# A change to a kernel

A Trainium2 kernel in raw Bass. Each change is traced through the code before it is run; then its result is given, and at the end why.

## The inputs

The reference program's inputs, by name, type and shape:

~~~text
x: float32 [4, 512, 128]
ctx_1024: float32 [4, 32, 128]
mask_BxSxS2_bf1: bool [4, 512, 32]
mask_BxS2_bf1: bool [4, 32]
mask_BxS2_ff1: float32 [4, 32]
L0_xattn_qkv_w: float32 [384, 128]
L0_xattn_qkv_b: float32 [384]
L0_xattn_sa_out_w: float32 [128, 128]
L0_xattn_sa_out_b: float32 [128]
L0_xattn_in_proj_w: float32 [384, 128]
L0_xattn_in_proj_b: float32 [384]
L0_xattn_mha_out_w: float32 [128, 128]
L0_xattn_mha_out_b: float32 [128]
L0_xattn_lin1_w: float32 [512, 128]
L0_xattn_lin1_b: float32 [512]
L0_xattn_lin2_w: float32 [128, 512]
L0_xattn_lin2_b: float32 [128]
L0_xattn_ln1_g: float32 [128]
L0_xattn_ln1_b: float32 [128]
L0_xattn_ln2_g: float32 [128]
L0_xattn_ln2_b: float32 [128]
L0_xattn_ln3_g: float32 [128]
L0_xattn_ln3_b: float32 [128]
L0_ffn_w_switch: float32 [128, 8]
L0_ffn_b_switch: float32 [8]
L0_ffn_w1: float32 [8, 128, 512]
L0_ffn_b1: float32 [8, 512]
L0_ffn_w2: float32 [8, 512, 128]
L0_ffn_b2: float32 [8, 128]
L1_xattn_Wq: float32 [128, 128]
L1_xattn_Wkv: float32 [128, 256]
L1_xattn_Wo: float32 [128, 128]
L1_ffn_slot_query: float32 [1, 16, 128]
L1_ffn_d_Wq: float32 [128, 128]
L1_ffn_d_Wk: float32 [128, 128]
L1_ffn_d_Wv: float32 [128, 128]
L1_ffn_d_Wo: float32 [128, 128]
L1_ffn_d_bq: float32 [128]
L1_ffn_d_bk: float32 [128]
L1_ffn_d_bv: float32 [128]
L1_ffn_d_bo: float32 [128]
L1_ffn_c_Wq: float32 [128, 128]
L1_ffn_c_Wk: float32 [128, 128]
L1_ffn_c_Wv: float32 [128, 128]
L1_ffn_c_Wo: float32 [128, 128]
L1_ffn_c_bq: float32 [128]
L1_ffn_c_bk: float32 [128]
L1_ffn_c_bv: float32 [128]
L1_ffn_c_bo: float32 [128]
L1_ffn_e_ln_g: float32 [16, 128]
L1_ffn_e_ln_b: float32 [16, 128]
L1_ffn_e_W1: float32 [16, 128, 512]
L1_ffn_e_b1: float32 [16, 512]
L1_ffn_e_Wg: float32 [16, 128, 512]
L1_ffn_e_bg: float32 [16, 512]
L1_ffn_e_W2: float32 [16, 512, 128]
L1_ffn_e_b2: float32 [16, 128]
L2_xattn_Wq: float32 [64, 128]
L2_xattn_Wk: float32 [64, 128]
L2_xattn_Wv: float32 [64, 128]
L2_xattn_Wout: float32 [128, 64]
L2_ffn_w_g: float32 [128, 8]
L2_ffn_c_fc: float32 [8, 128, 512]
L2_ffn_c_proj: float32 [8, 512, 128]
L3_xattn_wq: float32 [128, 128]
L3_xattn_bq: float32 [128]
L3_xattn_wk: float32 [128, 128]
L3_xattn_bk: float32 [128]
L3_xattn_wv: float32 [128, 128]
L3_xattn_bv: float32 [128]
L3_xattn_wo: float32 [128, 128]
L3_xattn_bo: float32 [128]
L3_ffn_router_w: float32 [8, 128]
L3_ffn_w1: float32 [8, 128, 256]
L3_ffn_b1: float32 [8, 256]
L3_ffn_w2: float32 [8, 256, 128]
L3_ffn_b2: float32 [8, 128]
~~~

## The kernel

This version passes the check below. Parts that the changes do not touch are left out, as marked.

~~~python
from contextlib import ExitStack
import numpy as np
import concourse.bass as bass
from concourse import mybir
ALU = mybir.AluOpType
ACT = mybir.ActivationFunctionType
AX = mybir.AxisListType
F32 = mybir.dt.float32
BF16 = mybir.dt.bfloat16
F32R = mybir.dt.float32r
U8 = mybir.dt.uint8
U32 = mybir.dt.uint32
P = 128
B = 4
S = 512
D = 128
NK = 32
C = S // P
E = 8
SE = 16
SLOTS = 16
# ... lines 22 to 27 left out
ATT = {
# ... lines 29 to 55 left out
SEQ0 = [("stats", None, "x"), ("scale", "xn"), ("fuse",), ("turn", "xn", D, None, None), ("keys",), ("out", "L0so"),
# ... lines 57 to 60 left out
        ("stats", "out", "r"), ("scale", "x3"), ("gain",), ("stats", "x3", "x"), ("scale", "xn"),
        ("turn", "xn", D, None, None), ("router", "wr0"),
        ("count", "m0"), ("invert",)]
SEQ1 = [("stats", "m0", "x", "only"), ("turn", "x", D, None, None), *folded("L1"),
        ("stats", "out2", "x"), ("scale", "xn"), ("turn", "xn", D, None, "CB"), ("project", "Dk"), ("values",),
# ... lines 66 to 73 stand in the diff
LEAD = 6
BUSY_TURN = (4, 5, 5, 4)
NORM_X3 = 4
X3_SCALE = [q for q in SEQ0 if q[0] == "scale"].index(("scale", "x3"))
# ... lines 78 to 86 left out
ALL_TURNS = [q[1] for q in SEQ0 + SEQ1 + SEQ2 + SEQ3 if q[0] == "turn"]
MIX_TURN = {q[3:]: i for i, q in enumerate(ALL_TURNS) if q.startswith("mix")}
def tiles_of(k):
    return BY_TOKEN[ALL_TURNS[k][3:]] if ALL_TURNS[k].startswith("mix") else tuple(range(B))
def told(k):
# ... lines 92 to 108 stand in the diff
           ("L2q", 128), ("L2k", 64), ("L2v", 64),
           ("L3q", 128), ("L3k", 128), ("L3v", 128), ("L3o", 128),
           ("Dq", 128), ("Dk", 128), ("Dv", 128), ("Do", 128),
           ("CBq", 128), ("CBk", 128), ("CBv", 128), ("CBo", 128),
           ("wr0", 8), ("wr2", 8), ("wr3", 8)]
# ... lines 114 to 143 left out
SQ_AT, SQ_N = places(SQUARES)
# ... lines 145 to 178 left out
def build(nc, ins, out):
    ctx = ExitStack()
    with ctx:
        def sb(name, shape, dt=F32):
            return ctx.enter_context(nc.sbuf_tensor(name, shape, dt))
        def under(name, shape, dt=F32R):
# ... lines 185 to 191 left out
        xs = r_[:, :].rearrange("p (a d) -> p a d", d=D + 1)
# ... lines 193 to 195 left out
        xT = sb("xT", [P, B, S])
# ... lines 197 to 204 left out
        wout2 = sb("wout2", [64, D])
# ... lines 206 to 233 left out
        for n in ("L0", "CB"):
            a = ATT[n]
            KB[n] = by_b(kv[:, 0:B * a["R"]])
            KR[n] = by_b(kr[:, 0:B * a["R"]])
# ... lines 238 to 245 stand in the diff
        rz = sb("rz", [P, S])
# ... lines 247 to 254 left out
        kts = sb("kts", [P, B * NK])
        rep = sb("rep", [P, B, P])
        vr = sb("vr", [P, B, D])
# ... lines 258 to 264 stand in the diff
        kf_t = xT[:, 0, 0:2 * B * NK]
        madd_t = sb("madd_t", [P, B, C, NK])
        madd2 = sb("madd2", [P, B, NK])
        m3c = sb("m3c", [P, B])
        m3r = sb("m3r", [P, B, NK], F32R)
        row0_r = sb("row0_r", [P, 1], F32R)
        neg = sb("neg", [P, NEG_N], F32R)
        lg = sb("lg", [P, B * C, E])
# ... lines 273 to 276 left out
        oh = sb("oh", [P, 2 * B * C, E], BF16)
        tri = sb("tri", [P, P], BF16)
        ones = sb("ones", [P, P], BF16)
        negmean = sb("negmean", [P, B * C])
# ... lines 281 to 301 left out
        pair = rep[:, 0:2, :].rearrange("p a (h s) -> p (a h) s", s=SLOTS)
# ... lines 303 to 326 left out
        tok_d = {"m2": nc.dram_tensor("tok2", (E * CAP2, D + 1), F32, kind="Internal").ap()}
        res_d = {"m0": nc.dram_tensor("res0", (B * S, D), F32, kind="Internal").ap(),
                 "m2": nc.dram_tensor("res2", (2 * B * S, D), F32, kind="Internal").ap()}
        ps = [ctx.enter_context(nc.psum_tensor(f"ps{i}", [P, 512], F32)) for i in range(8)]
# ... lines 331 to 356 left out
        var_ready, rstd_ready = tile_sems("var_ready"), tile_sems("rstd_ready")
# ... lines 358 to 361 left out
        out_mm = sem("out_mm")
# ... lines 363 to 367 left out
        f_mm, f_sb, f_exp = sem("f_mm"), sem("f_sb"), sem("f_exp")
# ... lines 369 to 372 left out
        centred = sem("centred")
        dq_mm, qblk_ready, dv_mm, dv_sb, da_mm, att_ready = (
            sem(n) for n in ("dq_mm", "qblk_ready", "dv_mm", "dv_sb", "da_mm", "att_ready"))
        dmax, dnorm, dp_mm, dp_sb = (tile_sems(n) for n in ("dmax", "dnorm", "dp_mm", "dp_sb"))
        nm_ready, tok_act = sem("nm_ready"), sem("tok_act")
# ... lines 378 to 382 left out
        def W(name):
            return sq[:, slice(*SQ_AT[name])]
# ... lines 385 to 389 left out
        def K(name):
            return con[:, slice(*CON_AT[name])]
        ident = K("ident")
        def bc(ap, shape, axes):
            for i in axes:
                ap = ap.unsqueeze(i)
            return ap.to_broadcast(shape)
        units0 = {"m0": 0, "whole": 4 * E, "m2": 4 * E + C * (B - 1)}
        done0 = {"m0": 0, "whole": E, "m2": E + B - 1}
        cols = lambda c: slice(P * c, P * c + P)
        KV = {"L0": 0, "CB": 1, "L3": 2}
        vf_t = {"L1": rep[:, :, :].rearrange("p b (c h k) -> p b c h k", c=2, h=2),
# ... lines 402 to 419 left out
        for a in PLACED.values():
# ... lines 421 to 424 left out
            a["gb"] = a["nb"] * a["eg"]
# ... lines 426 to 431 stand in the diff
            return big[:, 2:4, t, :].rearrange("p g (c n) -> p g c n", c=C)[:, :, c, :]
# ... lines 433 to 447 left out
        def _(sp):
# ... lines 449 to 455 left out
            sp.dma_start(wout2[:, :], ins["wout2"]).then_inc(ld_w2, 16)
# ... lines 457 to 465 left out
            sp.dma_start(mask2[:, :, :], ins["mask2"].to_broadcast([P, B * NK]).rearrange("p (b k) -> p b k", b=B)).then_inc(ld_s, 16)
            sp.dma_start(mask3[:, :, :], ins["mask3"].to_broadcast([P, B * NK]).rearrange("p (b k) -> p b k", b=B)).then_inc(ld_s, 16)
# ... lines 468 to 529 left out
        def _(pe):
            mm = nc.tensor.matmul
            n = dict(turn=0, proj=0, smax=0, att=0, blk=0, g=0, h=0, normed=0, after_average=0, mix=0, raw=0)
# ... lines 533 to 539 stand in the diff
                mixes = src.startswith("mix")
                n["raw"] += src == "x"
                tok, raw_k = told(k), n["raw"]
                normed = None if n["after_average"] or mixes or src == "x" else n["normed"] - 1
                n["after_average"] = 0
                def stage(t):
# ... lines 546 to 553 left out
                    if normed is not None:
                        pe.wait_ge(tok_act, 4 * normed + t + 1)
# ... lines 556 to 562 left out
                        last = nc.tensor.transpose(ps[2 * t + (src == "xs")][:, cols(c)], from_, ident)
                    last.then_inc(turned, 1)
                return stage
            def project(name):
# ... lines 567 to 570 left out
                def stage(t):
                    pe.wait_ge(xT_ready, turns(k, t))
                    mm(ps[2 * t + 1][0:width, :], w, xT[:, t, :], start=True, stop=True).then_inc(proj_mm, 1)
# ... lines 574 to 590 left out
            def up(f):
                k, blk = n["turn"] - 1, n["blk"]
                n["blk"] += 1
                def stage(t):
                    if f == 0:
                        pe.wait_ge(xT_ready, turns(k, t))
                        pe.wait_ge(ld_w2, 32)
                    if f >= 2:
                        pe.wait_ge(blk_sb[t], blk - 1)
                    mm(ps[2 * t + 1 - f % 2][:, :], W("L0l1")[:, cols(f)], xT[:, t, :], start=True, stop=True).then_inc(blk_mm[t], 1)
# ... lines 601 to 603 left out
                def stage(t):
                    pe.wait_ge(blk_sb[t], blk)
                    for c in range(C):
                        for f in range(4):
                            last = mm(ps[2 * t + 1][:, cols(c)], big[:, f, t, cols(c)], W("L0l2")[:, cols(f)], start=f == 0, stop=f == 3)
                    last.then_inc(out_mm, 1)
# ... lines 610 to 636 left out
                def stage(t):
                    pe.wait_ge(s_max[t], smax)
                    for c in range(C):
                        last = nc.tensor.transpose(ps[2 * t][0:H, cols(c)], mx[:, C * t + c, 0:H], ident)
                    last.then_inc(m_turned, 1)
                n["att"] += 1
                return stage
            def prob(name, g0):
                a = ATT[name]
                RB, H, PD, m = (a[i] for i in ("RB", "H", "PD", "at_once"))
# ... lines 647 to 649 left out
                def stage(t):
# ... lines 651 to 656 left out
                    for g in range(g0, g0 + m):
                        mine = slice(rows * g, rows * (g + 1))
# ... lines 659 to 663 left out
            def mix(name):
# ... lines 665 to 670 left out
                mine = lambda j: K(name + "_of")[:, 32 * j % (hb * dh):32 * j % (hb * dh) + 32]
                def stage(t):
# ... lines 673 to 688 left out
                                  start=True, stop=True)
# ... lines 690 to 700 stand in the diff
                    last.then_inc(s_mm[t], 1)
# ... lines 702 to 704 left out
            def fout(name):
                k = n["turn"] - 1
                def stage(t):
                    pe.wait_ge(xT_ready, turns(k, t))
                    for i in range(ATT[name]["H"]):
                        for j in range(2):
                            half_ = slice(64 * j, 64 * j + 64)
                            w = VF[name].shape[2]
                            last = mm(ps[2 * t + j][:, w * i:w * (i + 1)], big[half_, 0, t, 256 + P * i:256 + P * (i + 1)], VF[name][half_, t, :],
                                      start=True, stop=True)
                    last.then_inc(out_mm, 1)
# ... lines 716 to 726 stand in the diff
                return stage
            def values():
                k = n["turn"] - 1
                def stage(t):
                    pe.wait_ge(xT_ready, turns(k, t))
                    for c in range(C):
                        last = mm(ps[2 * t][:, cols(c)], xT[:, t, cols(c)], W("Dv"), start=True, stop=True)
                    last.then_inc(dv_mm, 1)
                return stage
            def dscore(g):
# ... lines 737 to 746 left out
            def dturn():
                def stage(t):
                    for g in range(2):
                        pe.wait_ge(dnorm[t], g + 1)
                        for c in range(C):
                            last = nc.tensor.transpose(ps[2 * t + 1 - g][:, cols(c)], big[:, g, t, cols(c)], ident)
                        last.then_inc(dp_mm[t], 1)
                return stage
            def daverage():
                def stage(t):
                    pe.wait_ge(dp_sb[t], 2)
                    o = ps[2 * t][:, 0:2 * P]
                    for c in range(C):
                        last = mm(o, r[:, C * t + c, :], probs_T(t, c), start=c == 0, stop=c == C - 1)
                    last.then_inc(da_mm, 1)
# ... lines 762 to 764 left out
            def count(name):
# ... lines 766 to 788 left out
            def fuse():
                def stage(t):
                    if t == 0:
                        pe.wait_ge(ld_vo, 16)
                        pe.wait_ge(ld_c, 32)
                        mm(ps[7][:, 0:D], W("L0v"), W("L0so"), start=True, stop=True)
                        mm(ps[7][:, D:2 * D], V("L0bv").to_broadcast([P, P]), W("L0so"), start=True, stop=True).then_inc(fuse_mm, 1)
                return stage
            def keys():
                def stage(t):
                    if t == 0:
                        pe.wait_ge(ld_w, 16)
                        pe.wait_ge(fused, 2)
                        prepare("L0", keys_in)
                return stage
            def sum_fetched():
                def stage(t):
                    pe.wait_ge(back[t], 16 * 2)
                    for c in range(C):
                        for q in range(2):
                            last = mm(ps[2 * t][:, cols(c)], diagonal(B * C * q + C * t + c), yg[:, t, q, c, :], start=q == 0, stop=q == 1)
                    last.then_inc(out_mm, 1)
                return stage
            make = dict(sum=sum_fetched, turn=turn, project=project, fuse=fuse, keys=keys, out=out_tokens, up=up, down=down, score=score, maxima=maxima, prob=prob,
                        mix=mix, fscore=fscore, fsoft=fsoft, fout=fout, router=router, values=values, dscore=dscore, dturn=dturn,
                        daverage=daverage, count=count, invert=invert, scale=scale)
            def prepare(name, keys):
# ... lines 816 to 820 left out
                mm(ps[kb_][0:a["PD"], 0:B * a["nk"]], W(name + "k"), keys, start=True, stop=True).then_inc(k_mm, 1)
# ... lines 822 to 831 left out
            def fold_weights():
                for i, (w, m) in enumerate((("L1k", P), ("L1v", P), ("L2k", 64), ("L2v", 64))):
                    last = mm(ps[0][0:m, cols(i)], W(w), keys_in, start=True, stop=True)
                last.then_inc(f_mm, 1)
                pe.wait_ge(f_sb, 1)
                pe.wait_ge(centred, 1)
                low, high = slice(0, 64), slice(64, P)
                mm(ps[1][:, cols(0)], W("L1q")[low, :], kf_t[low, cols(0)], start=True, stop=True)
                mm(ps[5][:, cols(0)], W("L1q")[high, :], kf_t[high, cols(0)], start=True, stop=True)
                mm(ps[1][:, cols(1)], W("L2q")[low, :], kf_t[low, cols(1)], start=True, stop=True)
                mm(ps[5][:, P:P + E], rz[:, 0:P], W("wr2"), start=True, stop=True).then_inc(f_mm, 1)
            def fold_values():
# ... lines 844 to 850 stand in the diff
                for c in range(nb):
                    mm(ps[1][:, 0:(nb + 1) * E], ones[:, :], bc(oh[:, c, :], [P, nb + 1, E], [1]), start=c == 0, stop=False)
# ... lines 853 to 928 left out
                        last = nc.tensor.transpose(ps[b // 4][:, cols(b % 4)], xg[:, g % 2, b * (D + 1):b * (D + 1) + D] if name == "m2" else xg0[:, g * gb + b, :], ident)
# ... lines 930 to 1047 left out
            def slot_experts():
# ... lines 1049 to 1051 left out
                mm(ps[0][:, 0:D], attT[:, :], W("Do"), start=True, stop=True).then_inc(slot_mm, 1)
# ... lines 1053 to 1089 left out
            wavefront(make, SEQ0)
            placed("m0", 0, ld_m0, [])
            pe.wait_ge(gy_st[1], stores("m0", PLACED["m0"]["n"] // 2))
# ... lines 1093 to 1099 stand in the diff
            wavefront(make, SEQ3)
            mixture(w3, 256, ld_m3, b2_blocks)
        @block.scalar
        def _(act):
            A = nc.scalar.activation
            n = dict(turn=0, proj=0, blk=0, h=0, moe=0, norm=0, scale=0, smax=0)
            def turn(src, width, affine, fold):
                k = n["turn"]
                n["turn"] += 1
                def stage(t):
# ... lines 1110 to 1112 left out
                    if affine:
                        A(xT[:, t, :], ps[2 * t][:, :], ACT.Identity, bias=V("b" + affine), scale=V("g" + affine)).then_inc(xT_ready, 1)
                    elif src == "soft":
                        A(big[:, 0, t, 256:256 + P * width], ps[2 * t][:, 0:P * width], ACT.Identity).then_inc(xT_ready, 1)
                    elif src == "xs":
                        A(xT[:, t, :], ps[2 * t + 1][:, :], ACT.Identity).then_inc(xT_ready, 1)
                        A(qTR[:, t, :], ps[2 * t + 1][:, :], ACT.Identity).then_inc(x_high, 1)
                    else:
                        A(xT[:, t, :], ps[2 * t][:, :], ACT.Identity).then_inc(xT_ready, 1)
# ... lines 1122 to 1128 left out
                def stage(t):
                    act.wait_ge(proj_mm, 4 * k + t + 1)
                    A(qT[:, t, :], ps[2 * t + 1][:, :], ACT.Identity, bias=V(bias) if bias else 0.0).then_inc(proj_ready, 1)
                    if name in ("L0q", "CBq", "L3q"):
                        A(qR[:, t, :], ps[2 * t + 1][:, :], ACT.Identity,
                          bias=V(bias) if bias else 0.0).then_inc(qR_ready, 1)
# ... lines 1135 to 1147 left out
                return stage
            def fsoft(name):
# ... lines 1150 to 1156 stand in the diff
                        last = A(mine, mine, ACT.Exp, scale=rstd[:, c:c + 1])
                    last.then_inc(f_exp, 1)
                return stage
            def counted(name, u=None):
                n["smax"] += 1
            def up(f):
                blk = n["blk"]
                n["blk"] += 1
                def stage(t):
                    act.wait_ge(blk_mm[t], blk + 1)
                    A(big[:, f, t, :], ps[2 * t + 1 - f % 2][:, :], ACT.Relu, bias=V("L0bl1", f)).then_inc(blk_sb[t], 1)
                return stage
            def dscore(g):
                blk = n["blk"]
                n["blk"] += 1
                def stage(t):
                    act.wait_ge(dmax[t], g + 1)
                    A(big[:, g, t, :], ps[2 * t + 1 - g][:, :], ACT.Exp, bias=dm[:, t, g:g + 1],
                      scale=ATT["CB"]["scale"], accum_out=dsum[:, t, g:g + 1]).then_inc(blk_sb[t], 1)
                return stage
            def dturn():
                def stage(t):
                    for g in range(2):
                        act.wait_ge(dp_mm[t], g + 1)
                        A(big[:, 2 + g, t, :], ps[2 * t + 1 - g][:, :], ACT.Identity).then_inc(dp_sb[t], 1)
                return stage
            def stats(added, dst, raw=None):
                n["norm"] += 1
                return None
            def scale(where):
                k, norm = n["scale"], n["norm"]
# ... lines 1188 to 1190 left out
                def stage(t):
                    act.wait_ge(nm_ready, 4 * k + t + 1)
                    for c in range(C * t + (C - ACT_SHARE if where == "xn" else 0), C * t + C):
                        last = A(dst[:, c, 0:D], src[:, c, :], ACT.Identity, bias=negmean[:, c:c + 1], scale=rstd[:, c:c + 1])
                    last.then_inc(tok_act, 1)
                return stage
            def router(name):
# ... lines 1198 to 1207 left out
            def keys():
                def stage(t):
                    if t == B - 1:
                        round_keys("L0")
# ... lines 1212 to 1251 left out
                def stage(t):
                    for f in range(2):
                        mix_unit(0, t, f)
# ... lines 1255 to 1278 left out
            A(eu, uu, ACT.Silu).then_inc(e_silu, 1)
# ... lines 1280 to 1286 stand in the diff
            whole_expert(ACT.Gelu, (B - 1,))
            wavefront(make, SEQ3)
# ... lines 1289 to 1291 left out
        def _(dve):
# ... lines 1293 to 1295 left out
            def link(i):
                n["chain"] += 1
                i.then_inc(dve_chain, 1)
                dve.wait_ge(dve_chain, n["chain"])
            def chunks(t):
                return slice(C * t, C * t + C)
            def stats(added, dst, raw=None):
                n["norm"] += 1
                n["raw"] += bool(raw)
                fold, out_k, raw_k = n["fold"], n["out"], n["raw"]
# ... lines 1306 to 1308 left out
                def stage(t):
                    tt = chunks(t)
                    def summed(i):
                        if not raw:
                            link(i)
                            return
                        i.then_inc(sum_ready, 1)
                        dve.wait_ge(sum_ready, 4 * raw_k + t - 3)
                    if fold:
                        dve.wait_ge(res_ready, 4 * (fold - 1) + t + 1)
                    if added == "out":
                        dve.wait_ge(out_mm, 4 * out_k + t + 1)
# ... lines 1321 to 1325 left out
                    elif added == "out2":
                        dve.wait_ge(out_mm, 4 * out_k + t + 1)
                        for j in range(2):
                            mine = slice(C * t + 2 * j, C * t + 2 * j + 2)
# ... lines 1330 to 1336 left out
                    elif added == "m2":
                        dve.wait_ge(out_mm, 4 * out_k + t + 1)
# ... lines 1339 to 1348 left out
                    i.then_inc(var_ready[t], 1)
                return stage
            def scale(where):
                k = n["norm"]
                src = r if where == "xn" and k in (2, 3) else x
                dst = {"xn": xn}.get(where)
# ... lines 1355 to 1361 stand in the diff
                    i.then_inc(tok_ready, 1)
                return stage
            def turn(src, width, affine, fold):
# ... lines 1365 to 1367 left out
            def score(name, u):
                a = ATT[name]
                R, H, cpu = (a[i] for i in ("R", "H", "cpu"))
                n["smax"] += 1
                smax = n["smax"]
                def stage(t):
                    dve.wait_ge(s_mm[t], smax)
                    c0 = C * t + u * cpu
                    src = ps[2 * t + u % 2][:, 0:cpu * R].rearrange("p (c h k) -> p c h k", c=cpu, h=H)
                    v.tensor_reduce(mx[:, c0:c0 + cpu, 0:H], src, AX.X, ALU.max).then_inc(s_max[t], 1)
                return stage
            def maxima(name):
                H, att = ATT[name]["H"], n["att"]
                n["att"] += 1
                def stage(t):
                    dve.wait_ge(m_turned, 4 * att + t + 1)
                    v.tensor_copy(mT[0:H, t, :], ps[2 * t][0:H, :]).then_inc(mT_ready, 1)
                return stage
            def fscore(name):
                n["smax"] += 1
# ... lines 1388 to 1394 stand in the diff
                    link(v.tensor_reduce(top, soft(name, t), AX.X, ALU.max))
                    v.tensor_tensor(soft(name, t), soft(name, t), bc(top, [P, C, H, NK], [3]), ALU.subtract).then_inc(s_max[t], 1)
                return stage
            def fsoft(name):
                f, H = n["soft"], ATT[name]["H"]
                n["soft"] += 1
                def stage(t):
                    dve.wait_ge(f_exp, 4 * f + t + 1)
                    total = rs[:, chunks(t), 0:H]
                    link(v.tensor_reduce(total, soft(name, t), AX.X, ALU.add))
                    link(v.reciprocal(total, total))
                    v.tensor_tensor(soft(name, t), soft(name, t), bc(total, [P, C, H, NK], [3]), ALU.mult).then_inc(tok_ready, 1)
                return stage
            def mix(name):
# ... lines 1409 to 1411 left out
                G, hb, dh, H = (ATT[name][i] for i in ("G", "hb", "dh", "H"))
                turn_k = told(MIX_TURN[name])
                def by_token(t):
                    if name == "L0":
                        dve.wait_ge(res_ready, 4 * (fold - 1) + t + 1)
                    for j in range(2):
                        dve.wait_ge((z_mm, av_mm)[j], 4 * k + t + 1)
                        mine = slice(C * t + 2 * j, C * t + 2 * j + 2)
                        both = ps[2 * t + j][:, 0:2 * G * (hb * dh + hb)].rearrange("p (a n) -> p a n", a=2 * G)
# ... lines 1421 to 1426 left out
                def stage(t):
# ... lines 1428 to 1434 left out
                    dve.wait_ge(av_mm, 4 * att + t + 1)
# ... lines 1436 to 1441 stand in the diff
                    dve.wait_ge(lg_mm, 4 * k + t + 1)
                    s_ = ps[2 * t + 1][:, 0:C * E].rearrange("p (c e) -> p c e", e=E)
# ... lines 1444 to 1454 stand in the diff
                    dve.wait_ge(dv_mm, t + 1)
                    v.tensor_copy(r[:, chunks(t), :], ps[2 * t][:, :].rearrange("p (c d) -> p c d", c=C)).then_inc(dv_sb, 1)
                return stage
            def dscore(g):
                blk = dblk0 + g
                def stage(t):
                    dve.wait_ge(blk_mm[t], blk + 1)
                    link(v.tensor_reduce(dm[:, t, g:g + 1], ps[2 * t + 1 - g][:, :], AX.X, ALU.max))
                    v.tensor_scalar(dm[:, t, g:g + 1], dm[:, t, g:g + 1], -ATT["CB"]["scale"], None, ALU.mult).then_inc(dmax[t], 1)
                return stage
            dblk0 = sum(banks_used(q) for q in SEQ0 + SEQ1)
            def normed():
                def stage(t):
                    for g in range(2):
                        dve.wait_ge(blk_sb[t], dblk0 + g + 1)
                        link(v.reciprocal(drs[:, t, g:g + 1], dsum[:, t, g:g + 1]))
                        v.tensor_scalar(big[:, g, t, :], big[:, g, t, :], drs[:, t, g:g + 1], None, ALU.mult).then_inc(dnorm[t], 1)
                return stage
            def daverage():
# ... lines 1474 to 1483 left out
            def first_largest(src, dst, kk):
                m = kk.stop - kk.start
                link(v.tensor_reduce(gm[:, kk], src, AX.X, ALU.max))
                link(v.tensor_tensor(gt[:, kk, :], src, bc(gm[:, kk], [P, m, E], [2]), ALU.is_equal))
                link(v.tensor_tensor(gt[:, kk, :], gt[:, kk, :], bc(K("first"), [P, m, E], [1]), ALU.mult))
                link(v.tensor_reduce(gs[:, kk], gt[:, kk, :], AX.X, ALU.max))
                v.tensor_tensor(dst, gt[:, kk, :], bc(gs[:, kk], [P, m, E], [2]), ALU.is_equal).then_inc(oh_ready, 1)
# ... lines 1491 to 1499 left out
            def count(name):
                k = 0 if name == "m0" else 1
                def stage(t):
                    dve.wait_ge(cum_mm, 4 * k + t + 1)
                    counted = ps[2 * t][:, 0:C * E].rearrange("p (c e) -> p c e", e=E)
# ... lines 1505 to 1522 left out
            def prepared(name):
# ... lines 1524 to 1536 left out
                RB, PD = a["RB"], a["PD"]
# ... lines 1538 to 1544 left out
            def fuse():
                def stage(t):
                    if t == 0:
                        dve.wait_ge(fuse_mm, 1)
                        v.tensor_tensor(W("L0v"), ps[7][:, 0:D], ident, ALU.add).then_inc(fused, 1)
                        dve.wait_ge(ld_r0, 16)
                        v.tensor_tensor(ROW("so_b"), ROW("so_b"), ps[7][:, D:2 * D], ALU.add).then_inc(fused, 1)
                return stage
            def keys():
                def stage(t):
                    if t == 0:
                        dve.wait_ge(ld_r, 32)
                        prepared("L0")
                return stage
            def heads():
# ... lines 1560 to 1567 left out
            def up(f):
                if f != 1:
                    return None
                def stage(t):
                    if t == 0:
                        dve.wait_ge(ld_w2, 32)
                        at = SQ_AT["L1q"][0]
                        both = sq[:, at:at + 2 * (SQ_AT["L2q"][0] - at)].rearrange("p (i n) -> p i n", i=2)[:, :, 0:D]
                        v.tensor_scalar(rz[:, 0:P], ident, -1.0 / D, None, ALU.add)
                        link(v.tensor_reduce(gm[:, 0:2], both, AX.X, ALU.add))
                        link(v.tensor_scalar(gm[:, 0:2], gm[:, 0:2], 1.0 / D, None, ALU.mult))
# ... lines 1579 to 1585 stand in the diff
                part = lambda i, m: ps[0][0:m, cols(i)].rearrange("p (b k) -> p b k", b=B)
                v.tensor_copy(kf_t[:, cols(0)], ps[0][:, cols(0)])
                v.tensor_copy(kf_t[0:64, cols(1)], ps[0][0:64, cols(2)])
                for c in range(2):
                    v.tensor_tensor(vf_t["L1"][:, :, c, :, :], bc(part(1, P), [P, B, 2, NK], [2]),
                                    bc(K("L1_dim"), [P, B, 2, NK], [1, 3]), ALU.mult)
                v.tensor_copy(vf_t["L2"], bc(part(3, 64), [64, B, C, NK], [2])).then_inc(f_sb, 1)
            def folded_keys():
                dve.wait_ge(f_mm, 2)
                for h in range(2):
# ... lines 1596 to 1608 stand in the diff
                dve.wait_ge(dq_mm, 1)
                link(v.tensor_scalar(dqT[:, :], ps[2][:, 0:SLOTS], V("Dbq"), None, ALU.add))
                v.tensor_tensor(qblk[:, :, :], bc(dqT[:, :], [P, SE, SLOTS], [1]), bc(K("CB_dim"), [P, SE, SLOTS], [2]),
# ... lines 1612 to 1630 left out
            def whole_low_of(t):
# ... lines 1632 to 1634 left out
                v.tensor_tensor(whole_low[:, t % 2, :], xT[:, t, :], qTR[:, t, :].bitcast(F32), ALU.subtract).then_inc(low_ready, 1)
            def whole_out(t):
                dve.wait_ge(gy_mm, done0["last"] + 1 if t == B - 1 else done0["whole"] + t + 1)
                v.tensor_copy(whole_y[:, chunks(t), :], ps[6 + t % 2][:, :].rearrange("p (c d) -> p c d", c=C)).then_inc(gy_sb, 1)
# ... lines 1639 to 1750 left out
            dve.wait_ge(slot_mm, 5)
# ... lines 1752 to 1762 stand in the diff
            whole_low_of(0)
# ... lines 1764 to 1815 left out
        def _(pool):
            g_ = nc.gpsimd
# ... lines 1818 to 1820 left out
            def link(i):
                n["chain"] += 1
                i.then_inc(pool_chain, 1)
                pool.wait_ge(pool_chain, n["chain"])
            def rstd_of(rows, t, width, done):
                tt = slice(C * t, C * t + width)
                link(g_.tensor_scalar(rstd[0:rows, tt], mv[0:rows, tt, 1], EPS, None, ALU.add))
                g_.tensor_tensor(rstd[0:rows, tt], rstd[0:rows, tt], half[0:rows, 0:width], ALU.pow).then_inc(done, 1)
            def stats(added, dst, raw=None):
                n["norm"] += 1
                k = n["norm"]
                def stage(t):
                    pool.wait_ge(var_ready[t], k)
# ... lines 1834 to 1847 stand in the diff
                n["turn"] += 1
                normed = n["scale"] - 1
                if not fold:
                    return None
                def stage(t):
                    pool.wait_ge(tok_ready, 4 * k + t + 1)
                    pool.wait_ge(tok_act, 4 * normed + t + 1)
                    tt = slice(C * t, C * t + C)
# ... lines 1856 to 1869 left out
            def up(f):
# ... lines 1871 to 1874 left out
                def stage(t):
                    tt = slice(C * t, C * t + C)
                    g_.tensor_tensor(x[:, tt, :], x[:, tt, :], bc(ROW("b3"), [P, C, D], [1]), ALU.add).then_inc(b3_in, 1)
                return stage
            def maxima(name):
                if name not in ("CB", "L3"):
                    return None
                mix, w, width, loaded = ("m2", moe_w, 512, ld_m2) if name == "CB" else ("m3", w3, 256, ld_m3)
                def stage(t):
                    if t == 0:
                        pool.wait_ge(loaded, 32 * E)
                    if name == "L3" or t < 2:
                        for e in (2 * t, 2 * t + 1):
                            split_expert(mix, w, width, e)
# ... lines 1889 to 1897 left out
            def router(name):
# ... lines 1899 to 1901 left out
                def stage(t):
                    pool.wait_ge(x_high, B + t + 1)
                    g_.tensor_tensor(xnR[:, t, :], xT[:, t, :], qTR[:, t, :].bitcast(F32), ALU.subtract).then_inc(x_low, 1)
                return stage
            def count(name):
                def stage(t):
                    pool.wait_ge(oh_ready, t + 1)
                    tt = slice(C * t, C * t + C)
                    g_.tensor_tensor(named[:, tt, :, :], bc(oh[:, tt, :], [P, C, 2, E], [2]),
                                     bc(K("pair")[:, 2 * C * t:2 * C * t + 2 * C].rearrange("p (c j) -> p c j", j=2), [P, C, 2, E], [3]),
                                     ALU.mult).then_inc(named_ready, 1)
# ... lines 1913 to 1931 left out
                def stage(t):
                    if t == 0:
                        pool.wait_ge(cleared, 48)
                    pool.wait_ge(idx_ready, 4 * k + t + 1)
                    pool.wait_ge(tok_act, 4 * xs_scaled + t + 1)
                    for c in range(C * t, C * t + C):
                        send(name, c)
# ... lines 1939 to 1955 left out
            def values_by_heads(name):
# ... lines 1957 to 1971 left out
                g_.tensor_copy(VZ[name][:, :, :, a["hb"] * dh:], bc(sel, [P, nz, G, a["hb"]], [1, 1])).then_inc(kv_ready, 1)
# ... lines 1973 to 1975 left out
            def heads():
                fold = residual.pop()
                def stage(t):
                    if t == 0:
                        values_by_heads("L0")
                    fold(t)
# ... lines 1982 to 1984 left out
            def keys():
                def stage(t):
                    if t == 0:
                        keys_by_heads("L0")
                return stage
            make = dict(keys=keys, heads=heads, project=project, count=count, stats=stats, scale=scale, turn=turn, up=up, maxima=maxima, fscore=fscore, router=router)
# ... lines 1991 to 2000 left out
            g_.memset(zero[:, D:D + 1], SKIP).then_inc(zeroed, 1)
            g_.memset(attT[:, :], 0.0).then_inc(zeroed, 1)
            g_.memset(half[:, :], -0.5).then_inc(minus_half, 1)
# ... lines 2004 to 2011 left out
            g_.memset(hTm[:, :], 0.0).then_inc(slot_zero, 1)
# ... lines 2013 to 2015 left out
            g_.memset(uTm[:, :, :], 0.0).then_inc(slot_zero, 1)
            pool.wait_ge(slot_rows, 6)
            repeat("CB", oT[:, :, :])
# ... lines 2019 to 2025 stand in the diff
            pool.wait_ge(sent, SENT)
            by_heads("L3")
            deliver("m2", 1)
            wavefront(make, SEQ3)
# ... lines 2030 to 2094 left out
~~~

## The check

Each version is built for the chip and then run in the instruction-level simulator with its race detector on. The run must end, and the outputs must be finite and agree with the reference within bounds. A version can fail by a data race, a semaphore race, a deadlock, NaN or inf, wrong values, a read of memory that it has not written, or a refusal by the build. The simulator fills memory that was never written with NaN and refuses most reads of bytes that still belong to an earlier tile.

## Change 1, to the kernel above

~~~diff
--- before.py
+++ after.py
@@ -66,8 +66,8 @@
         ("dscore", 0), ("dscore", 1), ("dnorm",), ("dturn",), ("daverage",)]
 SEQ2 = [*attention("CB"), ("out", "CBo"),
         ("stats", "out", "x", "only"), ("turn", "x", D, None, None), *folded("L2"),
-        ("stats", "out2", "x", "also"), ("turn", "x", D, None, None), ("router", "wr2"), ("count", "m2"), ("place", "m2"), ("turn", "xs", D, None, None)]
-CHOICE = SEQ2.index(("router", "wr2"))
+        ("choose",), ("stats", "out2", "x", "also"), ("router", "wr2"), ("count", "m2"), ("turn", "xs", D, None, None)]
+CHOICE = SEQ2.index(("choose",))
 SEQ3 = [("sum",), ("stats", "m2", "x"), ("scale", "xn"), ("turn", "xn", D, None, "L3"), ("project", "L3q"), *attention("L3"),
         ("out", "L3o"), ("stats", "out", "x"), ("scale", "xn"), ("turn", "xn", D, None, None), ("router", "wr3"), ("gap",), ("first",)]
 AHEAD = 2 * B
@@ -92,17 +92,18 @@
     return sum(q not in ("x", "xs") for q in ALL_TURNS[:k])
 def turns(k, t):
     return sum(len(tiles_of(i)) for i in range(k)) + sum(i <= t for i in tiles_of(k))
-def wavefront(make, seq, late=None, rising=None):
-    stages = [make[name](*how) if name in make else None for name, *how in seq]
+def staged(make, seq):
+    return [make[name](*how) if name in make else None for name, *how in seq]
+def skewed(stages, seq, late=None):
     for step in range(len(stages) + B - 1):
         order = list(reversed(range(B)))
         if late and 0 <= step - B + 1 < len(seq) and seq[step - B + 1][0] == late:
             order = order[1:] + order[:1]
-        if rising and step >= rising:
-            order = list(range(B))
         for t in order:
             if 0 <= step - t < len(stages) and stages[step - t]:
                 stages[step - t](t)
+def wavefront(make, seq, late=None):
+    skewed(staged(make, seq), seq, late)
 SQUARES = [("L0v", 128), ("L0so", 128), ("L0q", 128), ("L0k", 128), ("L0mv", 128), ("L0o", 128),
            ("L0l1", 512), ("L0l2", 512),
            ("L1q", 128), ("L1k", 128), ("L1v", 128), ("L1o", 128),
@@ -238,8 +239,9 @@
             VZ[n] = kv[:, NL0:NL0 + B * (D + a["H"])].rearrange("p (b g n) -> p b g n", b=B, g=a["G"])
             VZ_AT[n] = lambda t: t
         KR["L3"] = kvR
-        KF = {n: sb("kf_" + n, [P, B, ATT[n]["R"]]) for n in ("L1", "L2")}
-        VF = {"L1": sb("vf_L1", [P, B, D]), "L2": sb("vf_L2", [P, B, 2 * D])}
+        KF = {"L1": sb("kf_L1", [P, B, ATT["L1"]["R"]]), "L2": sb("kf_L2", [P, B, NK + E])}
+        VF = {"L1": sb("vf_L1", [P, B, D]), "L2": sb("vf_L2", [P, B, 2 * D + 2 * E])}
+        vf_turned = xT[:, 1, :]
         n3 = len(BY_TOKEN["L3"])
         VZ["L3"] = VF["L1"][:, :, :].rearrange("p a b -> p (a b)")[:, 0:n3 * (D + 16)].rearrange("p (b g n) -> p b g n", b=n3, g=4)
         VZ_AT["L3"] = BY_TOKEN["L3"].index
@@ -258,7 +260,7 @@
         st = sb("st", [P, B * C, 6])
         mv = sb("mv", [P, B * C, 2])
         rstd = sb("rstd", [P, B * C])
-        half = sb("half", [P, C])
+        half = sb("half", [P, 2 * C])
         early = sb("early", [P, 1])
         mx = sb("mx", [P, B * C, 16])
         rs = sb("rs", [P, B * C, 16])
@@ -426,6 +428,9 @@
             a["pieces"] = 1 if a["cap"] <= 512 else 2
             a["N"] = a["cap"] // a["pieces"]
         done0["last"] = done0["m2"] + PLACED["m2"]["n"] * PLACED["m2"]["nb"]
+        PAIRED = sum(q[0] == "stats" for q in SEQ0 + SEQ1 + SEQ2)
+        def rstds(t, k):
+            return k - (t == 2 and k >= PAIRED)
         def soft(name, t):
             return big[:, 0, t, 0:C * ATT[name]["R"]].rearrange("p (c h k) -> p c h k", c=C, h=ATT[name]["H"])
         def probs_T(t, c):
@@ -533,7 +538,7 @@
             source = {"xn": xn, "xs": xs, "x": x}
             wq = {"L0q": W("L0q"), "Dk": W("Dk"), "CBq": W("CBq"), "L3q": W("L3q")}
             wout = {"L0so": W("L0v"), "L0o": W("L0o"), "CBo": W("CBo"), "L3o": W("L3o")}
-            wr = {k: W(k) for k in ("wr0", "wr2", "wr3")}
+            wr = {k: W(k) for k in ("wr0", "wr3")}
             def turn(src, width, affine, fold):
                 k = n["turn"]
                 n["turn"] += 1
@@ -690,11 +695,11 @@
                     last.then_inc(av_mm, 1)
                 return stage
             def fscore(name):
-                k, R = n["turn"] - 1, ATT[name]["R"]
+                k, R = n["turn"] - 1, KF[name].shape[2]
                 n["smax"] += 1
                 def stage(t):
                     pe.wait_ge(xT_ready, turns(k, t))
-                    pe.wait_ge(f_sb, 3)
+                    pe.wait_ge(f_sb, 5)
                     for q in range(C):
                         c = chunk_at(name, q)
                         last = mm(ps[2 * t + 1][:, R * q:R * (q + 1)], xT[:, t, cols(c)], KF[name][:, t, :], start=True, stop=True)
@@ -716,11 +721,11 @@
                 return stage
             def router(name):
                 k = n["turn"] - 1
-                n["normed"] += name == "wr2"
+                if name == "wr2":
+                    n["normed"] += 1
+                    return None
                 def stage(t):
                     pe.wait_ge(xT_ready, turns(k, t))
-                    if name == "wr2" and t == 0:
-                        pe.wait_ge(centred, 2)
                     for c in range(C):
                         last = mm(ps[2 * t + 1][:, c * E:(c + 1) * E], xT[:, t, cols(c)], wr[name], start=True, stop=True)
                     last.then_inc(lg_mm, 1)
@@ -844,7 +849,12 @@
                 for b in range(B):
                     mm(ps[3][:, cols(b)], vf_t["L1"][:, b, :, :, :].rearrange("p c h k -> p (c h k)"), W("L1o"), start=True, stop=True)
                 for b in range(B):
-                    last = mm(ps[4][:, cols(b)], vf_t["L2"][:, b, :, :].rearrange("p c k -> p (c k)"), wout2[:, :], start=True, stop=True)
+                    mm(ps[4][:, cols(b)], vf_t["L2"][:, b, :, :].rearrange("p c k -> p (c k)"), wout2[:, :], start=True, stop=True)
+                mm(ps[5][:, :], wout2[:, :], vf_t["L2"].rearrange("p b c k -> p (b c k)"), start=True, stop=True).then_inc(f_mm, 1)
+                pe.wait_ge(centred, 2)
+                pe.wait_ge(f_sb, 3)
+                for b in range(B):
+                    last = mm(ps[2][:, E * b:E * b + E], vf_turned[:, cols(b)], W("wr2"), start=True, stop=True)
                 last.then_inc(f_mm, 1)
             def count_second():
                 nb = B * C
@@ -1093,7 +1103,12 @@
             keep_busy(ps[2], BUSY - 4)
             wavefront(make, SEQ1)
             slot_experts()
-            wavefront(make, SEQ2, None, CHOICE)
+            stages = staged(make, SEQ2)
+            skewed(stages[:CHOICE], SEQ2)
+            *_, counted, rows_turned = stages
+            for t in range(B):
+                counted(t)
+                rows_turned(t)
             placed("m2", 1, ld_m2, ["L3"])
             whole_expert(ld_m2, True)
             keep_busy(ps[2], BUSY_RETURN)
@@ -1150,7 +1165,7 @@
                 smax, norm, R = n["smax"], n["norm"], ATT[name]["R"]
                 def stage(t):
                     act.wait_ge(s_max[t], smax)
-                    act.wait_ge(rstd_ready[t], norm)
+                    act.wait_ge(rstd_ready[t], rstds(t, norm))
                     for q in range(C):
                         c = C * t + chunk_at(name, q)
                         mine = big[:, 0, t, R * q:R * (q + 1)]
@@ -1280,7 +1295,16 @@
             act.wait_ge(e_h, 2)
             A(eg, gg, ACT.Silu).then_inc(e_silu, 1)
             round_keys("CB")
-            wavefront(make, SEQ2, None, CHOICE)
+            stages = staged(make, SEQ2)
+            skewed(stages[:CHOICE], SEQ2)
+            *_, scaled, _, rows_turned = stages
+            for t in range(2):
+                scaled(t)
+                rows_turned(t)
+            for t in range(2, B):
+                scaled(t)
+            for t in range(2, B):
+                rows_turned(t)
             chances()
             whole_expert(ACT.Gelu, range(B - 1))
             placed("m2", 1, ACT.Gelu, None)
@@ -1355,7 +1379,7 @@
                 if where == "x3":
                     return None
                 def stage(t):
-                    dve.wait_ge(rstd_ready[t], k)
+                    dve.wait_ge(rstd_ready[t], rstds(t, k))
                     for c in range(C - ACT_SHARE):
                         i = v.tensor_scalar(dst[:, C * t + c, 0:D], src[:, C * t + c, :], mv[:, C * t + c, 0:1],
                                             rstd[:, C * t + c:C * t + c + 1], ALU.subtract, ALU.mult)
@@ -1388,7 +1412,12 @@
                 smax, H = n["smax"], ATT[name]["H"]
                 def stage(t):
                     dve.wait_ge(s_mm[t], smax)
-                    s_ = ps[2 * t + 1][:, 0:C * ATT[name]["R"]].rearrange("p (c h k) -> p c h k", c=C, h=H)
+                    if name == "L1":
+                        s_ = ps[2 * t + 1][:, 0:C * ATT[name]["R"]].rearrange("p (c h k) -> p c h k", c=C, h=H)
+                    else:
+                        both = ps[2 * t + 1][:, 0:C * (NK + E)].rearrange("p (c n) -> p c n", c=C)
+                        s_ = both[:, :, 0:NK].unsqueeze(2)
+                        v.tensor_copy(lg[:, chunks(t), :], both[:, :, NK:])
                     mask = bc(madd_t[:, t, :, :], [P, C, H, NK], [2]) if name == "L1" else bc(madd2[:, t, :], [P, C, H, NK], [1, 1])
                     top = mx[:, chunks(t), 0:H]
                     link(v.tensor_tensor(soft(name, t), s_, mask, ALU.add))
@@ -1436,6 +1465,8 @@
                     v.tensor_tensor(xT[:, t, :], ps[2 * t][:, :], rz[:, :], ALU.mult).then_inc(tok_ready, 1)
                 return stage
             def router(name):
+                if name == "wr2":
+                    return None
                 k = n["lg"]
                 n["lg"] += 1
                 def stage(t):
@@ -1444,11 +1475,18 @@
                     if name == "wr0":
                         link(v.tensor_tensor(lg[:, chunks(t), :], s_, bc(ROW("sw_b"), [P, C, E], [1]), ALU.add))
                         first_largest(lg[:, chunks(t), :], oh[:, chunks(t), :], chunks(t))
-                    elif name == "wr3":
+                    else:
                         v.tensor_copy(lg[:, chunks(t), :], s_).then_inc(lg_read, 1)
-                    else:
-                        link(v.tensor_copy(lg[:, chunks(t), :], s_))
-                        first_largest(lg[:, chunks(t), :], oh[:, chunks(t), :], chunks(t))
+                return stage
+            def choose():
+                out_k = n["out"]
+                def stage(t):
+                    dve.wait_ge(out_mm, 4 * out_k + t + 1)
+                    for j in range(2):
+                        mine = slice(C * t + 2 * j, C * t + 2 * j + 2)
+                        i = v.tensor_tensor(lg[:, mine, :], lg[:, mine, :], ps[2 * t + j][:, 2 * D:2 * D + 2 * E].rearrange("p (c e) -> p c e", c=2), ALU.add)
+                    link(i)
+                    first_largest(lg[:, chunks(t), :], oh[:, chunks(t), :], chunks(t))
                 return stage
             def values():
                 def stage(t):
@@ -1579,7 +1617,7 @@
                         v.tensor_tensor(both, both, bc(gm[:, 0:2], [P, 2, D], [2]), ALU.subtract).then_inc(centred, 1)
                 return stage
             make = dict(count=count, stats=stats, scale=scale, turn=turn, score=score, maxima=maxima, fscore=fscore, fsoft=fsoft, router=router,
-                        up=up, values=values, dscore=dscore, dnorm=normed, daverage=daverage, mix=mix, fuse=fuse, keys=keys, heads=heads)
+                        up=up, values=values, dscore=dscore, dnorm=normed, daverage=daverage, mix=mix, fuse=fuse, keys=keys, heads=heads, choose=choose)
             def fold_keys():
                 dve.wait_ge(f_mm, 1)
                 dve.wait_ge(kv_ready, 1)
@@ -1596,13 +1634,20 @@
                     v.tensor_scalar(KF["L1"][:, :, NK * h:NK * h + NK], ps[1 + 4 * h][:, cols(0)].rearrange("p (b k) -> p b k", b=B),
                                     ATT["L1"]["scale"], None, ALU.mult)
                 v.tensor_copy(W("wr2"), ps[5][:, P:P + E]).then_inc(centred, 1)
-                v.tensor_scalar(KF["L2"][:, :, :], ps[1][:, cols(1)].rearrange("p (b k) -> p b k", b=B),
+                v.tensor_copy(KF["L2"][:, :, NK:], bc(ps[5][:, P:P + E], [P, B, E], [1]))
+                v.tensor_scalar(KF["L2"][:, :, 0:NK], ps[1][:, cols(1)].rearrange("p (b k) -> p b k", b=B),
                                 ATT["L2"]["scale"], None, ALU.mult).then_inc(f_sb, 1)
             def folded_values():
                 dve.wait_ge(f_mm, 3)
+                v.tensor_copy(vf_turned, ps[5][:, :]).then_inc(f_sb, 1)
                 v.tensor_copy(VF["L1"][:, :, :], ps[3][:, :].rearrange("p (b d) -> p b d", b=B))
                 for c in range(2):
                     i = v.tensor_scalar(VF["L2"][:, :, D * c:D * c + D], ps[4][:, :].rearrange("p (b d) -> p b d", b=B),
+                                        K("parity")[:, c:c + 1], None, ALU.mult)
+                i.then_inc(f_sb, 1)
+                dve.wait_ge(f_mm, 4)
+                for c in range(2):
+                    i = v.tensor_scalar(VF["L2"][:, :, 2 * D + E * c:2 * D + E * c + E], ps[2][:, 0:B * E].rearrange("p (b e) -> p b e", b=B),
                                         K("parity")[:, c:c + 1], None, ALU.mult)
                 i.then_inc(f_sb, 1)
             def slot_queries():
@@ -1752,11 +1797,25 @@
             v.tensor_copy(oT[:, :, :].rearrange("p b (k j) -> p b k j", j=4),
                           slot_cols(ps[7][:, 0:P], "b k j")[:, :, 0:QK, :]).then_inc(slot_rows, 1)
             prepared("CB")
-            wavefront(make, SEQ2, "mix", CHOICE)
+            stages = staged(make, SEQ2)
+            skewed(stages[:CHOICE], SEQ2, "mix")
+            choose_, summed, _, placed_, _ = stages[CHOICE:]
+            summed(0)
+            summed(1)
+            choose_(0)
+            placed_(0)
+            summed(2)
+            summed(3)
+            choose_(1)
+            placed_(1)
+            choose_(2)
+            choose_(3)
+            placed_(2)
+            placed_(3)
             second_largest(False)
             first_largest(lg2[:, :, :], oh[:, nb:2 * nb, :], slice(0, nb))
-            for t in range(B):
-                dve.wait_ge(rstd_ready[t], n["norm"])
+            for t in (0, 1, 3):
+                dve.wait_ge(rstd_ready[t], rstds(t, n["norm"]))
             v.tensor_tensor(ga[:, :, :], ga[:, :, :], bc(rstd[:, :], [P, nb, E], [2]), ALU.mult).then_inc(gate_e, 1)
             dve.wait_ge(oh_ready, 2 * B + 1)
             link(v.tensor_tensor(lg2[:, :, :], oh[:, 0:nb, :], oh[:, nb:2 * nb, :], ALU.add))
@@ -1834,14 +1893,17 @@
                     if raw == "only":
                         rstd_of(P, t, C, rstd_ready[t])
                         return
-                    tt = slice(C * t, C * t + C)
+                    pair = k == PAIRED and t == 3
+                    if pair:
+                        pool.wait_ge(var_ready[2], k)
+                    tt = slice(C * (t - pair), C * t + C)
                     n["chain"] += 1
                     g_.tensor_scalar(rstd[:, tt], mv[:, tt, 1], EPS, None, ALU.add).then_inc(pool_chain, 1)
                     g_.tensor_scalar(negmean[:, tt], mv[:, tt, 0], -1.0, None, ALU.mult)
                     pool.wait_ge(pool_chain, n["chain"])
-                    g_.tensor_tensor(rstd[:, tt], rstd[:, tt], half[:, :], ALU.pow).then_inc(rstd_ready[t], 1)
-                    pool.wait_ge(rstd_ready[t], k)
-                    g_.tensor_tensor(negmean[:, tt], negmean[:, tt], rstd[:, tt], ALU.mult).then_inc(nm_ready, 1)
+                    g_.tensor_tensor(rstd[:, tt], rstd[:, tt], half[:, 0:C * (1 + pair)], ALU.pow).then_inc(rstd_ready[t], 1)
+                    pool.wait_ge(rstd_ready[t], rstds(t, k))
+                    g_.tensor_tensor(negmean[:, tt], negmean[:, tt], rstd[:, tt], ALU.mult).then_inc(nm_ready, 1 + pair)
                 return stage
             def turn(src, width, affine, fold):
                 k = told(n["turn"])
@@ -2019,7 +2081,15 @@
             by_heads("CB")
             repeat("L3", heads_in)
             link(g_.tensor_copy(xs[:, :, D], K("tokid")))
-            wavefront(make, SEQ2, None, CHOICE)
+            stages = staged(make, SEQ2)
+            skewed(stages[:CHOICE], SEQ2)
+            _, deviation, _, sent_away, _ = stages[CHOICE:]
+            deviation(0)
+            deviation(1)
+            sent_away(0)
+            deviation(3)
+            for t in range(1, B):
+                sent_away(t)
             pool.wait_ge(idx_ready, 2 * B + 1)
             for j in range(B * C, 2 * B * C):
                 send("m2", j)
~~~

### Trace

1. Hunks in order.
- SEQ2 loses its second x turn and "place" and gains ("choose",). CHOICE moves.
- `wavefront` splits into `staged` and `skewed`.
- KF["L2"] grows to NK+E = 40 columns, VF["L2"] to 2D+2E = 272. `vf_turned` aliases xT[:, 1, :]. `half` doubles.
- `PAIRED` and `rstds` lower tile 2's rstd_ready count by one.
- PE: `fscore` takes R from KF and waits f_sb 5. `router("wr2")` issues nothing. `fold_values` adds products into ps[5] and ps[2], and f_mm reaches 4.
- PE, ACT, DVE and Pool unroll the SEQ2 tail by hand.
- DVE: `fscore` copies logits to lg, `choose` adds the rest, and the folds write the new columns.
- Pool: tiles 2 and 3 share one rstd pass.

2. Do the unpackings pick the right stages? The tail is choose, stats, router, count, turn. DVE's `choose_, summed, _, placed_, _` has five names for five entries, and so has Pool's `_, deviation, _, sent_away, _`. ACT's `scaled, _, rows_turned` are router, count and turn; PE's `counted, rows_turned` are count and turn. The printed PE, DVE and Pool `make` dicts have no "place", so removing that entry loses no stage there. All names fit.

3. Shapes. L1: KF.shape[2] is its R, so nothing moves. L2: four chunks of 40 give 160 PSUM columns, and DVE reads `[:, 0:C * (NK + E)]` as [P, 4, 40]. The masked part becomes [P, 4, 1, 32], which equals `soft` if H is 1; `fout` with w = 272 writes columns 0..271 in that case. That is under 512, within one bank. `choose` reads 256:272 as two chunks of 8, matching `mine`, which also spans two.

4. Is the arithmetic the old router? The old logits were (x + out2) times the centred wr2. KF["L2"][:, :, NK:] holds ps[5][:, P:P+E], the centred wr2 repeated for each b, giving x·w. For out2: `mm(ps[5], wout2, vf_t["L2"])` is the transpose of the product in ps[4], [128, 512]. `vf_turned[:, cols(b)]` as stationary against W("wr2") yields [128, 8] for each b. The parity factor is applied as for the other VF columns. Summed, these are the old logits in another order of operations. `stats` lines 1330 to 1336, which could add another term, are left out.

5. f_sb counts. `fold_keys` gives 1, `folded_keys` 2, the vf_turned copy 3, VF's main columns 4, the router columns 5. PE needs 3 before reading vf_turned and waits 3; `fscore` waits 5. One engine, DVE, makes these increments in order. f_mm is 1, 2, then 3 on the ps[5] product, then 4. `dve.wait_ge(f_mm, 3)` also covers ps[3] and ps[4], because the Trainium skill's TensorE page says matmuls complete in program order. PE waits f_sb 3 while DVE's wait for f_mm 4 comes after that increment: no cycle.

6. Who still reads ps[5] when `fold_values` overwrites all of it? `folded_keys` reads ps[5] columns 0:128 (h = 1) and 128:136 after f_mm 2. `fold_values` itself has no wait before `mm(ps[5][:, :], ...)`; `centred` 2 comes afterwards, and even that increment precedes the KF["L2"] copy. If the two folds are called back to back, DVE's read and PE's write share bank 5 unordered, which the PSUM page of the Trainium skill calls a collision. The call sites are in left-out lines, so waits between them are not visible. This stays open, as a possible race and not a shown one.

7. The same question holds for ps[2]: DVE reads 32 columns after f_mm 4, and `keep_busy(ps[2], BUSY - 4)` comes before SEQ1. Between `placed("m0", ...)` and it stands `pe.wait_ge(gy_st[1], ...)`, on stores of expert output. If the fold lies inside or before `placed`, those stores depend on later evacuation copies, which may follow `folded_values` on the in-order DVE. The order is plausible; the deciding lines are left out.

8. xT[:, 1, :] as scratch. In SEQ1 ACT first writes xT[:, 1] after `turned`, which PE raises after its earlier matmuls, provided the fold precedes SEQ1 on PE; then the vf_turned read is complete. kf_t already uses xT[:, 0] over the same phase.

9. The DVE tail: summed 0, 1, choose 0, placed 0, summed 2, 3, choose 1, placed 1, choose 2, 3, placed 2, 3. Could PE overwrite ps[2t] before both readers finish? `count` puts its result in ps[2t], and its oh_ready wait is among left-out lines; choose(t), which raises oh_ready, follows summed(t) for every t. rows_turned(t), writing ps[2t+1], follows counted(t) on PE. So both reads come first if count keeps waiting for tile t's choice. out_k in `choose` is taken before the stats stage that consumes the same out_mm is staged, so both wait the same value. lg is written in `fscore`, many linked instructions before `choose`.

10. Deadlock walk. deviation 0 and 1 need summed 0 and 1, both first on DVE. ACT scales 0; PE counts 0 and turns rows 0; ACT copies them and scales 1. DVE placed(0) needs counted(0). Pool's sent_away(0) needs placed(0), then deviation(3) needs summed 2 and 3, which sit after placed(0) on DVE. ACT's scaled(2) and scaled(3) need nm_ready at 4k+3 and 4k+4, and the pair raises it by 2. ACT reaches them after rows_turned(1), needing counted(1) from choose(1), which does not need Pool's deviation(3). placed(2) needs counted(2), behind rows_turned(1). counted(3) follows rows_turned(2), needing scaled(2), and choose(3) already precedes placed(2). Everything drains.

11. The rstd pair. At k = PAIRED, t = 3 Pool waits var_ready[3] and var_ready[2], covers columns 8..15 with half[:, 0:8], and raises only rstd_ready[3]. Tile 2 is one short for ever, and `rstds(2, k)` is k-1 in DVE `scale` and Pool `stats`. DVE before the gates waits tiles 0, 1, 3; tile 3's count covers tile 2's columns. For earlier k `rstds` is unchanged.

12. Removing the x turn shifts ALL_TURNS; `turns` recomputes xT_ready, and `told` skips "x" and "xs". SEQ3 has no "x" turn, so PE's raw count is not used after. Space grows by 128 + 256 + 16 bytes per partition.

13. Weighing: counts, shapes, arithmetic and the unrolled orders agree. The riskiest new access is the full write of ps[5] after DVE's `folded_keys` reads, whose order must come from unseen call sites; ps[2] before `keep_busy` is second. No printed line shows the folds adjacent, and their separate functions on both engines suggest other work between them. The new VF and KF columns are closed by `pe.wait_ge(f_sb, 5)`. The forecast is a pass, with a PSUM race on bank 5 as the main alternative.

Verdict before the run: it passes the check (chance of passing: 64 in 100).

### Result

The version failed with a data race.

~~~text
PsumBankConflict: PSUM bank conflict (core 0): DVE READ(ps2) and the earlier PE WRITE(ps2) both use PSUM bank 2, partitions 0-31, and nothing orders them: the earlier instruction is PE instruction #460 and engine DVE is only synchronized with PE instructions through #450.
Prior Instruction I-882 :  PE Matmult out=[dt.float32@ps2_set:[[512, 128], [1, 512]]] in=[dt.bfloat16@tri_set:[[128, 128], [0, 4], [1, 128]], dt.bfloat16@ones_set:[[128, 128], [1, 128]]] start_tensor_calc=True stop_tensor_calc=True tile_size=(128, 128) tile_position=(0, 0) 
Current Instruction I-4509 : DVE TensorScalarPtr wait:S[f_mm]>=4 out=[dt.float32@vf_L2_set+256:[[1088, 128], [272, 4], [1, 8]]] in=[dt.float32@ps2_set:[[512, 128], [1, 32]], dt.float32@con_set+457:[[550, 128], [1, 1]]] op0=AluOpType.mult reverse0=False op1=AluOpType.bypass reverse1=False apply_transpose=False is_tensor_scalar_addr=False is_scalar_tensor_tensor=False is_tensor_tensor_scan=False negate_second_output=False 
~~~

## Trying a fix

Step 7 named this pair but judged its order plausible; the message shows none. DVE's I-4509 reads 32 columns of ps2 into vf_L2 at 256, the first router-column instruction of `folded_values`. Its wait `f_mm>=4` covers PE only through #450. The other access is PE #460, a later 512-column product of `tri` and `ones`, likely filler from a `keep_busy(ps[2], ...)`. The change set it off by placing the products `mm(ps[2][:, E * b:E * b + E], ...)` in that bank. A higher f_mm cannot help: the filler must wait for the read. PE lacks `f_sb` 5 there, since its first such wait stands in `fscore`. Waiting at the end of `fold_values` protects every later writer of banks 2, 3, 4 and 5; another bank would depend on left-out users.

~~~diff
--- before.py
+++ after.py
@@ -857,4 +857,5 @@
                     last = mm(ps[2][:, E * b:E * b + E], vf_turned[:, cols(b)], W("wr2"), start=True, stop=True)
                 last.then_inc(f_mm, 1)
+                pe.wait_ge(f_sb, 5)
             def count_second():
                 nb = B * C
~~~

PE issues nothing after the fold until DVE has read both parity halves of ps[2]. No cycle arises: PE has already passed `f_sb` 3, so DVE is inside `folded_values`, and it needs only `f_mm` 4, raised before the new wait. Counts and space are unchanged. The remaining risk is a fault that the first one hid, mainly in the hand-ordered tail of SEQ2 or in left-out waits on tile 2's lowered rstd_ready count. Chance of passing: 77 in 100.

The patched version passed the check.

The run confirms that ordering PE after both reads of ps[2] removes the conflict, and no second fault shows; the patched version was not run on a chip. The two reads take the same 32 columns, each time with another parity factor; they are not two halves of ps[2], as the text before the run put it. The patch cures the fault. It gives up the overlap of later PE work with the rest of `folded_values`, even for work on other banks. A narrower place is just before the first later write of ps[2]; naming `keep_busy` as that writer rests on left-out lines.

## Why change 1 failed

Before the change the same kind of filler was harmless here: the printed folds used banks 0, 1, 3, 4 and 5, not 2.

The rule comes from the message and the Trainium skill's PSUM page: two engines in one bank and quadrant at the same time collide, with error 1004 and mostly wrong data for the reader. A filler write that lands wholly before the read replaces the product with no error, so the result would be at risk on a chip too (not run).

The trace in hindsight. Step 7 had `keep_busy(ps[2], BUSY - 4)` and DVE's read of 32 columns side by side, and let them go as "The order is plausible". It supposed that the wait on `gy_st[1]` might carry DVE past `folded_values`; no printed line says so. The test was to ask which PE wait needs `f_sb` 5: the printed one is in `fscore`, and `keep_busy(ps[2], ...)` stands before `wavefront(make, SEQ1)`, ahead of it. A fresh use of a bank that the kernel names as filler target should have counted as the leading fault.

Step 13 ranked ps[5] above ps[2], which was the wrong way round. The ps[5] write of step 6 is unchanged in the patched version, so the checker did not object to it there; no printed line shows what orders it. Step 13's remark that separate functions suggest work between the folds was a guess used as support for a pass.

To carry over. When a change puts a result in another PSUM bank, list every later write by another engine than the reader to that bank in the quadrants it reads, filler matmuls included, and find for each the wait, direct or through other engines, that covers the reader's last read; the producer's own semaphore orders only the write before the read.
